# A change to a kernel

A Trainium2 kernel in Tile for eight cores. Each change is traced through the code before it is run; then its result is given, and at the end why.

## The inputs

From the reference program:

~~~python
kernel_name = 'mk_recurrent_d1_jaxref_r4_5c8bf4'
~~~

The reference program's inputs, by name, type and shape, before any split over the cores:

~~~text
L0_attn_x: bfloat16 [8, 512, 256]
L0_attn_W1q: bfloat16 [256, 256]
L0_attn_b1q: bfloat16 [256]
L0_attn_W2q: bfloat16 [256, 256]
L0_attn_b2q: bfloat16 [256]
L0_attn_W1k: bfloat16 [256, 256]
L0_attn_b1k: bfloat16 [256]
L0_attn_W2k: bfloat16 [256, 256]
L0_attn_b2k: bfloat16 [256]
L0_attn_W1v: bfloat16 [256, 256]
L0_attn_b1v: bfloat16 [256]
L0_attn_W2v: bfloat16 [256, 256]
L0_attn_b2v: bfloat16 [256]
L0_attn_ln_w: bfloat16 [256]
L0_attn_ln_b: bfloat16 [256]
L0_ffn_W1: bfloat16 [1024, 256]
L0_ffn_b1: bfloat16 [1024]
L0_ffn_W2: bfloat16 [256, 1024]
L0_ffn_b2: bfloat16 [256]
~~~

## The kernel

This version passes the check below.

~~~python
import concourse.bass as bass
from concourse import mybir
from concourse.libnrt import (
    PhysicalAddress,
    get_dma_mask_from_physical,
    logical_to_physical_core_id,
)
BF = mybir.dt.bfloat16
F32 = mybir.dt.float32
ACTF = mybir.ActivationFunctionType
ALU = mybir.AluOpType
AX = mybir.AxisListType
ENG = mybir.EngineType
P = 128
ALL = [list(range(8))]
SCALE = float(1.0 / (256.0 * 512.0) ** 0.5)
CHIP = ("core_a", "core_b", "hbm")
DIE = ("core_b", "hbm")
def input_shard_spec():
    return {
        "L0_attn_x": (CHIP, None, None),
        "L0_ffn_W1": (DIE, None),
        "L0_ffn_W2": (None, DIE),
        "L0_ffn_b1": (DIE,),
    }
def kernel(tc, ins, outs):
    nc = tc.nc
    out = outs[0]
    x = ins["L0_attn_x"]
    with (
        tc.sbuf_pool(name="const", bufs=1) as const,
        tc.sbuf_pool(name="work", bufs=2) as work,
        tc.psum_pool(name="ps", bufs=6) as psum,
        tc.psum_pool(name="pst", bufs=2) as psumt,
    ):
        def tile(shape, dt, name):
            return const.tile(shape, dt, name=name)
        xs = tile([P, 4, 256], BF, "xs")
        wsh = tile([P, 2, 2, 256], BF, "wsh")
        W1 = {n: tile([P, 2, 256], BF, f"w1{n}") for n in "qkv"}
        W2 = {n: tile([P, 2, 256], BF, f"w2{n}") for n in "qkv"}
        browA = tile([8, P], BF, "browA")
        browB = tile([4, P], BF, "browB")
        b2vr = tile([1, 256], BF, "b2vr")
        b2r = tile([1, 256], BF, "b2r")
        lnw = tile([P, 256], BF, "lnw")
        lnb = tile([P, 256], BF, "lnb")
        every = tile([1, 4, 2], F32, "every")
        wall = tile([P, 4, 2, 514], BF, "wall")
        recv = [tile([P, 8, 256], BF, f"recv{t}") for t in range(4)]
        def row(key, r):
            return ins[key].rearrange("(k p) -> k p", p=P) if r else ins[key].rearrange("(o c) -> o c", o=1)
        def wld(key):
            return ins[key].rearrange("(k p) c -> p k c", p=P)
        with (
            tc.collective(replica_groups=ALL, shared_outs=[every[:], wall[:]] + [r[:] for r in recv], sems=6) as cc,
            tc.manual_schedule(engines={ENG.PE, ENG.DVE, ENG.Activation, ENG.SP}),
        ):
            def spread(at, sem, one):
                for arm in tc.SwitchCoreId([ENG.Pool], n=256):
                    base = arm.logical - arm.logical % 8
                    rank = arm.logical % 8
                    par = arm.node_id_4 & 1
                    mates = [r for r in range(rank - rank % 4, rank - rank % 4 + 4) if r != rank]
                    phys = {r: logical_to_physical_core_id(base + r, par, trn_type="TRN2") for r in mates + [rank]}
                    emask = 0xFFFF
                    for r in mates:
                        emask &= get_dma_mask_from_physical(phys[rank], phys[r])
                    dsts = []
                    for r in mates:
                        pa = PhysicalAddress.from_phys(phys[r], node_id=arm.node_id_4)
                        dsts.append(bass.Dst(at((rank - r) % 4), rid=pa.rid, pnc=pa.pnc, write_sem=sem.sem))
                    if one:
                        emask &= -emask
                    cc.remote_dma_fused([bass.RemoteDMATransfer(dma_engine_mask=emask, src=bass.Src(at(0)), dsts=dsts)])
            xr = x[0].rearrange("(t p) c -> p t c", p=P)
            nc.sync.dma_start(out=xs[:, 0:2, :], in_=xr[:, 0:2, :])
            nc.scalar.dma_start(out=xs[:, 2:4, :], in_=xr[:, 2:4, :])
            nc.sync.dma_start(out=wsh[:, 0], in_=wld("L0_ffn_W1"))
            nc.scalar.dma_start(out=wsh[:, 1], in_=wld("L0_ffn_W2"))
            nc.scalar.preload_act_table(ACTF.Gelu)
            nc.sync.dma_start(out=W1["q"][:], in_=wld("L0_attn_W1q"))
            for i, n in enumerate("qkv"):
                nc.sync.dma_start(out=browA[2 * i : 2 * i + 2, :], in_=row(f"L0_attn_b1{n}", 1))
            nc.sync.dma_start(out=W1["k"][:], in_=wld("L0_attn_W1k"))
            nc.sync.dma_start(out=browA[6:8, :], in_=row("L0_ffn_b1", 1))
            nc.sync.dma_start(out=W1["v"][:], in_=wld("L0_attn_W1v"))
            nc.sync.dma_start(out=W2["q"][:], in_=wld("L0_attn_W2q"))
            nc.sync.dma_start(out=browB[0:2, :], in_=row("L0_attn_b2q", 1))
            nc.sync.dma_start(out=W2["k"][:], in_=wld("L0_attn_W2k"))
            nc.sync.dma_start(out=browB[2:4, :], in_=row("L0_attn_b2k", 1))
            nc.sync.dma_start(out=W2["v"][:], in_=wld("L0_attn_W2v"))
            nc.sync.dma_start(out=b2vr[:], in_=row("L0_attn_b2v", 0))
            nc.sync.dma_start(out=lnw[:], in_=row("L0_attn_ln_w", 0).broadcast_to([P, 256]))
            nc.sync.dma_start(out=lnb[:], in_=row("L0_attn_ln_b", 0).broadcast_to([P, 256]))
            nc.sync.dma_start(out=b2r[:], in_=row("L0_ffn_b2", 0))
            warm = tile([P, 512], BF, "warm")
            nc.vector.memset(warm[:], 0.0)
            mhalf = tile([P, 4], F32, "mhalf")
            nc.vector.memset(mhalf[:], -0.5)
            ones = tile([P, P], F32, "ones")
            nc.vector.memset(ones[:], 1.0 / 262144.0)
            epsr = tile([1, 2], F32, "epsr")
            nc.vector.memset(epsr[:], 1e-5 * 262144.0)
            onesb = tile([1, P], BF, "onesb")
            nc.vector.memset(onesb[:], 1.0)
            onec = tile([P, 1], F32, "onec")
            nc.vector.memset(onec[:], 1.0)
            ident = tile([P, P], BF, "ident")
            nc.gpsimd.memset(ident[:], 1.0)
            nc.gpsimd.affine_select(out=ident[:], in_=ident[:], compare_op=ALU.is_equal, fill=0.0, base=0, pattern=[[-1, P]], channel_multiplier=1)
            mask = tile([P, P], F32, "mask")
            nc.gpsimd.memset(mask[:], SCALE)
            nc.gpsimd.affine_select(out=mask[:], in_=mask[:], compare_op=ALU.is_ge, fill=0.0, base=0, pattern=[[1, P]], channel_multiplier=-1)
            def spin(n):
                for _ in range(n):
                    pw = psum.tile([P, 512], F32, name="pw", tag="ps")
                    nc.tensor.matmul(pw[:], warm[:, 0:P], warm[:], start=True, stop=True)
            st = tile([P, 4, 6], F32, "st")
            mv = tile([P, 4, 2], F32, "mv")
            ve = tile([P, 4], F32, "ve")
            rstd = tile([P, 4], F32, "rstd")
            xn = tile([P, 4, 256], BF, "xn")
            xnT = tile([P, 2, 512], BF, "xnT")
            def ln_stats(g):
                ts = (2 * g, 2 * g + 1)
                for t in ts:
                    nc.vector.bn_stats(out=st[:, t, :], in_=xs[:, t, :])
                for t in ts:
                    nc.vector.bn_aggr(out=mv[:, t, :], in_=st[:, t, :])
                sl = slice(2 * g, 2 * g + 2)
                nc.vector.tensor_scalar(out=ve[:, sl], in0=mv[:, sl, 1], scalar1=1e-5, scalar2=None, op0=ALU.add)
                nc.gpsimd.tensor_tensor(out=rstd[:, sl], in0=ve[:, sl], in1=mhalf[:, sl], op=ALU.pow)
            def ln_norm(g):
                for t in (2 * g, 2 * g + 1):
                    nc.vector.tensor_scalar(out=xn[:, t, :], in0=xs[:, t, :], scalar1=mv[:, t, 0:1], scalar2=rstd[:, t : t + 1], op0=ALU.subtract, op1=ALU.mult)
                pt = psumt.tile([P, 2, 2, P], BF, name="ptx", tag="pt")
                for t in range(2):
                    for k in range(2):
                        nc.tensor.transpose(pt[:, k, t, :], xn[:, 2 * g + t, k * P : (k + 1) * P], ident[:])
                (nc.vector.tensor_copy if g == 0 else nc.scalar.copy)(
                    xnT[:, :, g * 256 : (g + 1) * 256], pt[:].rearrange("p k t c -> p k (t c)")
                )
            spin(9)
            ln_stats(0)
            asum = tile([P, 2], F32, "asum")
            junk = tile([P, 512], BF, "junk")
            for i in range(2):
                nc.scalar.activation(out=junk[:], in_=wsh[:, i].rearrange("p a b -> p (a b)"), func=ACTF.Abs, accum_out=asum[:, i : i + 1])
            pg = psumt.tile([1, 2], F32, name="pg", tag="pt")
            nc.tensor.matmul(pg[:], onec[:], asum[:], start=True, stop=True)
            ptw = psumt.tile([P, 2, 512], BF, name="ptw", tag="pt")
            for b in range(2):
                for k in range(2):
                    nc.tensor.transpose(ptw[:, b, k * P : (k + 1) * P], wsh[:, 0, b, k * P : (k + 1) * P], ident[:])
                for k in range(2):
                    nc.tensor.transpose(ptw[:, b, 256 + k * P : 256 + (k + 1) * P], wsh[:, 1, k, b * P : (b + 1) * P], ident[:])
            wT = tile([P, 2, 512], BF, "wT")
            nc.scalar.copy(wT[:], ptw[:])
            nc.vector.tensor_copy(every[:, 0, :], pg[:])
            spread(lambda sl: every[0:1, sl, :], cc.sems[0], True)
            ln_stats(1)
            ln_norm(0)
            pbA = psumt.tile([P, 8], BF, name="pbA", tag="pt")
            nc.tensor.transpose(pbA[:], browA[:], ident[:8, :8])
            bA = tile([P, 8], F32, "bA")
            h = {n: tile([P, 2, 512], BF, f"h{n}") for n in "qkv"}
            hp = {}
            def layer1(g):
                for n in "qkv":
                    for m in range(2):
                        if g == 0:
                            hp[n, m] = psum.tile([P, 512], F32, name="ps", tag="ps")
                        for k in range(2):
                            nc.tensor.matmul(hp[n, m][:, g * 256 : (g + 1) * 256], W1[n][:, k, m * P : (m + 1) * P], xnT[:, k, g * 256 : (g + 1) * 256], start=k == 0, stop=k == 1)
            layer1(0)
            ln_norm(1)
            nc.vector.tensor_copy(bA[:], pbA[:])
            nc.vector.tensor_copy(wall[:, 0, :, 512], pbA[:, 6:8])
            nc.vector.memset(wall[:, 0, :, 513], 0.0)
            cc.wait_inc(cc.sems[0], 3, acquire=[every[:]])
            pgs = psumt.tile([P, 2], F32, name="pgs", tag="pt")
            for r in range(4):
                nc.tensor.matmul(pgs[:], ones[0:1, :], every[:, r, :], start=r == 0, stop=False)
            nc.tensor.matmul(pgs[:], ones[0:1, :], epsr[:], start=False, stop=True)
            gam = tile([P, 2], F32, "gam")
            nc.vector.reciprocal(out=gam[:], in_=pgs[:])
            for i in range(2):
                sl = slice(i * 256, (i + 1) * 256)
                nc.vector.tensor_scalar(out=wT[:, :, sl], in0=wT[:, :, sl], scalar1=gam[:, i : i + 1], scalar2=192.0, op0=ALU.mult, op1=ALU.add)
            nc.vector.tensor_scalar(out=wT[:], in0=wT[:], scalar1=193.0, scalar2=191.0, op0=ALU.min, op1=ALU.max)
            nc.vector.tensor_scalar(out=wall[:, 0, :, 0:512], in0=wT[:], scalar1=192.0, scalar2=None, op0=ALU.subtract)
            spread(lambda sl: wall[:, sl], cc.sems[1], False)
            layer1(1)
            for i, n in enumerate("qkv"):
                for m in range(2):
                    nc.scalar.activation(out=h[n][:, m, :], in_=hp[n, m][:], func=ACTF.Gelu, bias=bA[:, 2 * i + m : 2 * i + m + 1], scale=1.0)
            nc.scalar.preload_act_table(ACTF.Silu)
            pbB = psumt.tile([P, 4], BF, name="pbB", tag="pt")
            nc.tensor.transpose(pbB[:], browB[:], ident[:4, :4])
            bB = tile([P, 4], F32, "bB")
            nc.vector.tensor_copy(bB[:], pbB[:])
            qk = {n: tile([P, 2, 512], BF, f"{n}T") for n in "qk"}
            for i, n in enumerate("qk"):
                for m in range(2):
                    ps = psum.tile([P, 512], F32, name="ps", tag="ps")
                    for k in range(2):
                        nc.tensor.matmul(ps[:], W2[n][:, k, m * P : (m + 1) * P], h[n][:, k, :], start=k == 0, stop=k == 1)
                    nc.vector.tensor_scalar(out=qk[n][:, m, :], in0=ps[:], scalar1=bB[:, 2 * i + m : 2 * i + m + 1], scalar2=None, op0=ALU.add)
            v = tile([P, 4, 256], BF, "v")
            for g in range(2):
                ps = psum.tile([P, 2, 256], F32, name="ps", tag="ps")
                for t in range(2):
                    tt = 2 * g + t
                    nc.tensor.matmul(ps[:, t, :], onesb[:], b2vr[:], start=True, stop=False)
                    for k in range(2):
                        nc.tensor.matmul(ps[:, t, :], h["v"][:, k, tt * P : (tt + 1) * P], W2["v"][:, k, :], start=False, stop=k == 1)
                (nc.vector.tensor_copy if g == 0 else nc.scalar.copy)(v[:, 2 * g : 2 * g + 2, :], ps[:])
            sT = tile([P, 4, 512], BF, "sT")
            for j in range(4):
                w = 512 - j * P
                ps = psum.tile([P, 512], F32, name="ps", tag="ps")
                for k in range(2):
                    nc.tensor.matmul(ps[:, :w], qk["k"][:, k, j * P : (j + 1) * P], qk["q"][:, k, j * P :], start=k == 0, stop=k == 1)
                nc.vector.tensor_tensor(out=sT[:, j, j * P : (j + 1) * P], in0=ps[:, :P], in1=mask[:], op=ALU.mult)
                if w > P:
                    nc.scalar.activation(out=sT[:, j, (j + 1) * P :], in_=ps[:, P:w], func=ACTF.Copy, scale=SCALE)
            hf = tile([P, 8, 512], BF, "hf")
            def ffn1(g, on_dve):
                gs = slice(g * 256, (g + 1) * 256)
                for f in range(8):
                    ps = psum.tile([P, 256], F32, name="ps", tag="ps")
                    for k in range(2):
                        nc.tensor.matmul(ps[:], wall[:, f // 2, f % 2, k * P : (k + 1) * P], xnT[:, k, gs], start=k == 0, stop=k == 1)
                    b = wall[:, f // 2, f % 2, 512:513]
                    if f in on_dve:
                        nc.vector.tensor_scalar(out=hf[:, f, gs], in0=ps[:], scalar1=b, scalar2=0.0, op0=ALU.add, op1=ALU.max)
                    else:
                        nc.scalar.activation(out=hf[:, f, gs], in_=ps[:], func=ACTF.Relu, bias=b, scale=1.0)
            zs = {}
            def ffn2(t):
                ps = psum.tile([P, 256], F32, name="ps", tag="ps")
                nc.tensor.matmul(ps[:], onesb[:], b2r[:], start=True, stop=False)
                for f in range(8):
                    nc.tensor.matmul(ps[:], hf[:, f, t * P : (t + 1) * P], wall[:, f // 2, f % 2, 256:512], start=False, stop=f == 7)
                zs[t] = work.tile([P, 256], BF, name="gt", tag="gt")
                nc.scalar.activation(out=zs[t][:], in_=ps[:], func=ACTF.Silu)
            def final(t):
                nc.vector.tensor_tensor(out=zs[t][:], in0=zs[t][:], in1=s[:, t, :], op=ALU.mult)
                nc.vector.tensor_tensor(out=recv[t][:, 0, :], in0=zs[t][:], in1=xs[:, t, :], op=ALU.add)
            ost = tile([P, 4, 6], F32, "ost")
            omv = tile([P, 4, 2], F32, "omv")
            ove = tile([P, 4], F32, "ove")
            orstd = tile([P, 4], F32, "orstd")
            s = tile([P, 4, 256], BF, "s")
            ops = {}
            def att(i):
                ps = psum.tile([P, 256], F32, name="ps", tag="ps")
                ops[i] = ps
                for j in range(i + 1):
                    nc.tensor.matmul(ps[:], sT[:, j, i * P : (i + 1) * P], v[:, j, :], start=j == 0, stop=j == i)
            def ostats(ts):
                for i in ts:
                    nc.vector.bn_stats(out=ost[:, i, :], in_=ops[i][:])
                for i in ts:
                    nc.vector.bn_aggr(out=omv[:, i, :], in_=ost[:, i, :])
                sl = slice(ts[0], ts[-1] + 1)
                nc.vector.tensor_scalar(out=ove[:, sl], in0=omv[:, sl, 1], scalar1=1e-5, scalar2=None, op0=ALU.add)
                nc.gpsimd.tensor_tensor(out=orstd[:, sl], in0=ove[:, sl], in1=mhalf[:, sl], op=ALU.pow)
                for i in ts:
                    nc.vector.scalar_tensor_tensor(out=s[:, i, :], in0=ops[i][:], scalar=omv[:, i, 0:1], in1=lnw[:], op0=ALU.subtract, op1=ALU.mult)
            def oscale(ts):
                for i in ts:
                    nc.vector.scalar_tensor_tensor(out=s[:, i, :], in0=s[:, i, :], scalar=orstd[:, i : i + 1], in1=lnb[:], op0=ALU.mult, op1=ALU.add)
            cc.wait_inc(cc.sems[1], 48, acquire=[wall[:]])
            ffn1(0, (1, 3, 5))
            for i in range(4):
                att(i)
            ffn2(0)
            ostats((0, 1))
            ostats((2, 3))
            ffn1(1, ())
            ffn2(1)
            oscale((0, 1))
            final(0)
            final(1)
            oscale((2, 3))
            ffn2(2)
            final(2)
            ffn2(3)
            final(3)
            ov = out.rearrange("b (t p) c -> t p b c", p=P)
            for arm in tc.SwitchCoreId([ENG.Pool, ENG.SP], n=256):
                base = arm.logical - arm.logical % 8
                rank = arm.logical % 8
                par = arm.node_id_4 & 1
                phys = [logical_to_physical_core_id(base + r, par, trn_type="TRN2") for r in range(8)]
                if rank:
                    pa = PhysicalAddress.from_phys(phys[0], node_id=arm.node_id_4)
                    dmask = get_dma_mask_from_physical(phys[rank], phys[0])
                    for t in range(4):
                        cc.remote_dma(recv[t][:, rank, :], recv[t][:, 0, :], remote_sem=cc.sems[2 + t], pid=pa.pnc, routing_id=pa.rid, dma_engine_mask=dmask)
                else:
                    inc = sum(get_dma_mask_from_physical(phys[r], phys[0]).bit_count() for r in range(1, 8))
                    for t in range(4):
                        cc.wait_inc(cc.sems[2 + t], inc, acquire=[recv[t][:]])
                        nc.sync.dma_start(out=ov[t], in_=recv[t][:])
~~~

## The check

Each version is built for the chip and then run in the instruction-level simulator with its race detector on. The run must end, and the outputs must be finite and agree with the reference within bounds. A version can fail by a data race, a semaphore race, a deadlock, NaN or inf, wrong values, a read of memory that it has not written, or a refusal by the build. The simulator fills memory that was never written with NaN and refuses most reads of bytes that still belong to an earlier tile. Tile gives a tile its slot at its first write; tiles of one tag take their slots in the order in which the code first writes them, while other ready work may be reordered; a deadlock over slots is found when the kernel is built.

## Change 1, to the kernel above

~~~diff
--- before.py
+++ after.py
@@ -45,16 +45,17 @@
         b2r = tile([1, 256], BF, "b2r")
         lnw = tile([P, 256], BF, "lnw")
         lnb = tile([P, 256], BF, "lnb")
-        every = tile([1, 4, 2], F32, "every")
+        every = tile([5, 2], F32, "every")
         wall = tile([P, 4, 2, 514], BF, "wall")
         recv = [tile([P, 8, 256], BF, f"recv{t}") for t in range(4)]
         def row(key, r):
             return ins[key].rearrange("(k p) -> k p", p=P) if r else ins[key].rearrange("(o c) -> o c", o=1)
         def wld(key):
             return ins[key].rearrange("(k p) c -> p k c", p=P)
+        nc.vector.memset(every[:], 1e-5 * 262144.0)
         with (
             tc.collective(replica_groups=ALL, shared_outs=[every[:], wall[:]] + [r[:] for r in recv], sems=6) as cc,
-            tc.manual_schedule(engines={ENG.PE, ENG.DVE, ENG.Activation, ENG.SP}),
+            tc.manual_schedule(engines={ENG.PE, ENG.DVE, ENG.Activation, ENG.SP, ENG.Pool}),
         ):
             def spread(at, sem, one):
                 for arm in tc.SwitchCoreId([ENG.Pool], n=256):
@@ -72,7 +73,11 @@
                         dsts.append(bass.Dst(at((rank - r) % 4), rid=pa.rid, pnc=pa.pnc, write_sem=sem.sem))
                     if one:
                         emask &= -emask
-                    cc.remote_dma_fused([bass.RemoteDMATransfer(dma_engine_mask=emask, src=bass.Src(at(0)), dsts=dsts)])
+                        cc.remote_dma_fused([bass.RemoteDMATransfer(dma_engine_mask=emask, src=bass.Src(at(0)), dsts=dsts)])
+                    else:
+                        for r in mates:
+                            pa = PhysicalAddress.from_phys(phys[r], node_id=arm.node_id_4)
+                            cc.remote_dma(at((rank - r) % 4), at(0), remote_sem=sem, pid=pa.pnc, routing_id=pa.rid, dma_engine_mask=emask)
             xr = x[0].rearrange("(t p) c -> p t c", p=P)
             nc.sync.dma_start(out=xs[:, 0:2, :], in_=xr[:, 0:2, :])
             nc.scalar.dma_start(out=xs[:, 2:4, :], in_=xr[:, 2:4, :])
@@ -100,8 +105,6 @@
             nc.vector.memset(mhalf[:], -0.5)
             ones = tile([P, P], F32, "ones")
             nc.vector.memset(ones[:], 1.0 / 262144.0)
-            epsr = tile([1, 2], F32, "epsr")
-            nc.vector.memset(epsr[:], 1e-5 * 262144.0)
             onesb = tile([1, P], BF, "onesb")
             nc.vector.memset(onesb[:], 1.0)
             onec = tile([P, 1], F32, "onec")
@@ -122,15 +125,17 @@
             rstd = tile([P, 4], F32, "rstd")
             xn = tile([P, 4, 256], BF, "xn")
             xnT = tile([P, 2, 512], BF, "xnT")
-            def ln_stats(g):
+            def ln_stats(g, part=None):
                 ts = (2 * g, 2 * g + 1)
-                for t in ts:
-                    nc.vector.bn_stats(out=st[:, t, :], in_=xs[:, t, :])
-                for t in ts:
-                    nc.vector.bn_aggr(out=mv[:, t, :], in_=st[:, t, :])
                 sl = slice(2 * g, 2 * g + 2)
-                nc.vector.tensor_scalar(out=ve[:, sl], in0=mv[:, sl, 1], scalar1=1e-5, scalar2=None, op0=ALU.add)
-                nc.gpsimd.tensor_tensor(out=rstd[:, sl], in0=ve[:, sl], in1=mhalf[:, sl], op=ALU.pow)
+                if part != 1:
+                    for t in ts:
+                        nc.vector.bn_stats(out=st[:, t, :], in_=xs[:, t, :])
+                    for t in ts:
+                        nc.vector.bn_aggr(out=mv[:, t, :], in_=st[:, t, :])
+                    nc.vector.tensor_scalar(out=ve[:, sl], in0=mv[:, sl, 1], scalar1=1e-5, scalar2=None, op0=ALU.add)
+                if part != 0:
+                    nc.gpsimd.tensor_tensor(out=rstd[:, sl], in0=ve[:, sl], in1=mhalf[:, sl], op=ALU.pow)
             def ln_norm(g):
                 for t in (2 * g, 2 * g + 1):
                     nc.vector.tensor_scalar(out=xn[:, t, :], in0=xs[:, t, :], scalar1=mv[:, t, 0:1], scalar2=rstd[:, t : t + 1], op0=ALU.subtract, op1=ALU.mult)
@@ -157,9 +162,11 @@
                     nc.tensor.transpose(ptw[:, b, 256 + k * P : 256 + (k + 1) * P], wsh[:, 1, k, b * P : (b + 1) * P], ident[:])
             wT = tile([P, 2, 512], BF, "wT")
             nc.scalar.copy(wT[:], ptw[:])
-            nc.vector.tensor_copy(every[:, 0, :], pg[:])
-            spread(lambda sl: every[0:1, sl, :], cc.sems[0], True)
-            ln_stats(1)
+            ln_stats(1, 0)
+            nc.vector.tensor_copy(every[0:1, :], pg[:])
+            spread(lambda sl: every[sl : sl + 1, :], cc.sems[0], True)
+            ln_stats(1, 1)
+            spin(6)
             ln_norm(0)
             pbA = psumt.tile([P, 8], BF, name="pbA", tag="pt")
             nc.tensor.transpose(pbA[:], browA[:], ident[:8, :8])
@@ -180,9 +187,7 @@
             nc.vector.memset(wall[:, 0, :, 513], 0.0)
             cc.wait_inc(cc.sems[0], 3, acquire=[every[:]])
             pgs = psumt.tile([P, 2], F32, name="pgs", tag="pt")
-            for r in range(4):
-                nc.tensor.matmul(pgs[:], ones[0:1, :], every[:, r, :], start=r == 0, stop=False)
-            nc.tensor.matmul(pgs[:], ones[0:1, :], epsr[:], start=False, stop=True)
+            nc.tensor.matmul(pgs[:], ones[0:5, :], every[:], start=True, stop=True)
             gam = tile([P, 2], F32, "gam")
             nc.vector.reciprocal(out=gam[:], in_=pgs[:])
             for i in range(2):
~~~

### Trace

1. The hunks in order.
 - `every` goes from `[1, 4, 2]` to `[5, 2]` F32, and a DVE memset of 2.62144 over all five rows is placed ahead of `tc.collective`.
 - `ENG.Pool` joins the manual schedule.
 - With `one` false, `spread` sends three `cc.remote_dma` copies in place of one fused transfer (`wall`, `cc.sems[1]`).
 - `epsr` and its memset go.
 - `ln_stats` gains `part`: 0 is the DVE half, 1 is the Pool `pow`.
 - `ln_stats(1, 0)` moves ahead of the `every` copy, the `pow` follows the first spread, and `spin(6)` is added (tag `ps`).
 - The slot index of `every` becomes a partition index.
 - Five matmuls into `pgs` become one with K=5.

2. Who fills each row of `every` before the matmul reads it? The memset writes rows 0 to 4. `nc.vector.tensor_copy(every[0:1, :], pg[:])` then replaces row 0, on the same engine and under dependency tracking. Sender `rank` writes row `(rank - r) % 4` on mate r. For receiver 0, senders 1, 2, 3 write rows 1, 2, 3. For receiver 2, senders 0, 1, 3 write rows 2, 3, 1. For receiver 3, senders 0, 1, 2 write rows 1, 2, 3. Row 0 is never a target, because r differs from rank. Row 4 keeps 2.62144. All five rows hold data.

3. Does the new sum equal the old one? Before, four rows times 1/262144 plus `epsr` times 1/262144. Now `ones[0:5, :]` is `[5, 128]` and `every[:]` is `[5, 2]`, both fp32 from partition 0, giving `[128, 2]` = (row0+row1+row2+row3+2.62144)/262144. The old epsilon row is the fifth contraction row. `start=True, stop=True` clears the bits and overwrites, so `pgs` inherits nothing. Values agree apart from summation order.

4. Can a mate's write to rows 1 to 3 meet the local memset? This access pair is new: previously those slots had no local writer. The memset stands before `tc.collective(... shared_outs=[every[:], ...])`. The collective names `every[:]` as memory peers write, and its ready signals are what the peers wait for. With the memset traced earlier on that tile, the ready signal has a prior writer to follow. Placed inside the block the memset would lack that cover; placed outside, it has it. How the signal is built is not printed, so a small uncertainty stays, but the printed order is the one that protects these rows.

5. Is a one-row, 8-byte transfer from partition 0 to partition 1, 2 or 3 legal? It is a DMA, whose access pattern takes its partition from dim 0, and each slice has dim 0 of size 1. No later dim steps partitions, which is the form the Trainium skill's DMA page warns about. Partition starts of 1 to 3 are used only by the DMA; DVE touches rows 0:1 and 0:5, and PE 0:5, all from partition 0.

6. Is the count on `sems[0]` still 3? The `if one:` branch keeps `emask &= -emask`, one engine, and the fused call. Three senders give 1 each, total 3, matching `cc.wait_inc(cc.sems[0], 3, ...)`.

7. Does `sems[1]` still reach 48? The fused form reached 48 from three senders, so each contributed 16, one per bit of an `emask` of sixteen bits; the one-bit case giving 3 confirms the per-bit rule. The final block counts `cc.remote_dma` the same way, by `bit_count()` of its mask. Each sender now issues three copies with the same `emask`, but only one to any receiver: 16 per sender, 3 × 16 = 48. The wait equals the full total, so no partial landing passes it. `remote_sem=sem` is a `cc.sems` entry, the type that the final block passes.

8. Do the separate copies land in the right place? Source `wall[:, 0]` is `[128, 2, 514]` BF16; targets are `wall[:, 1..3]` of the same shape. For rank 5, mates are 4, 6, 7 and slots 1, 3, 2. `pa` is rebuilt inside the loop for each r, so the destination core changes with the slot. The earlier `dsts` list is left unused in this branch, without effect. Nothing writes `wall[:, 0]` after the spread; ffn1 and ffn2 only read it.

9. Can Pool in program order block? Its order: ident and mask, pow(0), spread 0, pow(1), spread 1, two ostats pows, final arm. Spread 0 waits for the `every` copy. On DVE that copy follows `ln_stats(0)` and `ln_stats(1, 0)`, which need only `xs`, and it needs `pg` from PE, which needs `onec` and the ACT sums. None of these needs pow(1). pow(1) then serves `ln_norm(1)`, later on DVE. Spread 1 needs the DVE writes of `wall`, which need `sems[0]` from mates whose spread 0 is equally free. The ostats pows come after `cc.sems[1]`, and spread 1 is already issued. No cycle appears, across cores included.

10. Do the PSUM tags still turn over? `ps`: 9 + 6 `pw` tiles, each written on PE and read by nobody, then six `hp` tiles in six slots. The first later `ps` tile follows `layer1(1)`, whose Gelu reads free the slots. `pt` with two slots: pg, ptw, ptx0, pbA, ptx1, pgs, pbB. ptx0 needs the `every` copy, which precedes `ln_norm(0)` on DVE; pbA needs the ACT copy of ptw; ptx1 needs the ptx0 copy; pgs needs the pbA copies, which precede the wait. Each releaser stands earlier on its queue.

11. Are the split statistics intact? `part=None` runs both halves for g=0. For g=1, part 0 writes `ve[:, 2:4]` and part 1 writes `rstd[:, 2:4]` from it, ahead of `ln_norm(1)`. `mhalf` is set earlier. No remaining line reads `epsr`. Pool touches only SBUF here.

12. Weighing: counts, slots, rows and queue orders all close. The riskiest new access is the memset of rows that peers write, closed by its place before `tc.collective` with `every[:]` in `shared_outs`; the change of transfer call for `wall` comes second and keeps 48. The forecast is that the version runs to the end with agreeing values.

Verdict before the run: it passes the check (chance of passing: 77 in 100).

### Result

The version passed the check.

## Why change 1 passed

A near version failed with a data race:

~~~text
concourse.bass_interp.WorkerRaceCondition: Worker process crashed during simulation: 1 (exit code 1), 2 (exit code 1), 3 (exit code 1), 4 (exit code 1), 5 (exit code 1), 7 (exit code 1), 8 (exit code 1)
Worker 1 raised bass_rust.RaceCondition: Multi-core race on every_120: prior op issued by core 0, current op issued by core 3 (detected on core 0)
WRITE(every_120) without proper synchronization with prior op WRITE(every_120) which is core 0 DVE instruction #4, but this WRITE is only synchronized with core 0 DVE instructions through #0.
[cut]
~~~

From that version to this one:

~~~diff
--- before.py
+++ after.py
@@ -53,4 +53,5 @@
         def wld(key):
             return ins[key].rearrange("(k p) c -> p k c", p=P)
+        nc.vector.memset(every[:], 1e-5 * 262144.0)
         with (
             tc.collective(replica_groups=ALL, shared_outs=[every[:], wall[:]] + [r[:] for r in recv], sems=6) as cc,
@@ -105,5 +106,4 @@
             ones = tile([P, P], F32, "ones")
             nc.vector.memset(ones[:], 1.0 / 262144.0)
-            nc.vector.memset(every[:], 1e-5 * 262144.0)
             onesb = tile([1, P], BF, "onesb")
             nc.vector.memset(onesb[:], 1.0)
~~~

The place that could most easily have broken is the new memset of all five rows of `every`. Rows 1 to 3 are also written by three mates through `spread(lambda sl: every[sl : sl + 1, :], cc.sems[0], True)`, and those writes come from other cores. The line that keeps it right is `nc.vector.memset(every[:], 1e-5 * 262144.0)` standing before `tc.collective(... shared_outs=[every[:], wall[:]] ...)`, so the peers' sends are ordered after it.

The near version had the same memset after `memset(ones[:], ...)`, inside the collective. Its message reports a WRITE to `every_120` issued by core 3 against core 0's "DVE instruction #4", with the sender synchronised "only ... through #0". Moving that one line is the whole difference. The memset is the fourth in the near version's order (`warm`, `mhalf`, `ones`, `every`), so #4 is it: the only other DVE write to `every` is the copy into row 0, which no peer writes. That the peers' sends into `every` are ordered only behind writes made before the collective is entered is read from the message and the move.

The rest closes: row 0 is rewritten by the `every` copy on DVE, row 4 stays 2.62144 and replaces `epsr`, and rows 1 to 3 are acquired by `cc.wait_inc(cc.sems[0], 3, acquire=[every[:]])` before the K=5 matmul. `wall` still receives 3 × 16 = 48.

On a chip. No chip run of this version is shown, and a pass in the simulator leaves that open.

The trace in hindsight. Step 4 decided it: it asked whether a mate's write could meet the local memset and closed it with the memset's place before `tc.collective`, which the near version's race confirms.

Step 7 says "an `emask` of sixteen bits"; the final mask value is not printed, but `emask = 0xFFFF` is only ever narrowed, so it has at most sixteen bits. At one count per bit, three senders reach 48 only with sixteen each, so the step holds.

Step 4 left open how the ready signal is built; the run settles that the printed order suffices in the simulator. Steps 4 and 7 rested partly on unprinted builder behaviour.

Recounted: 3 increments on `sems[0]`, five rows, 1e-5 × 262144 = 2.62144.

To carry over. When a local initialising write is added to bytes that other cores write, with no later signal that those cores wait for, check that it stands before the collective that lists the buffer in `shared_outs`; a later dependency on the same core does not hold back a peer's write.
